# A change to a kernel

A Trainium2 kernel in raw Bass. Each change is traced through the code before it is run; then its result is given, and at the end why.

## The inputs

From the reference program:

~~~python
kernel_name = 'mk_decoder_preln_d2_seqx_r8_535db0'
~~~

The reference program's inputs, by name, type and shape:

~~~text
x: float32 [8, 128, 256]
ctx_2048: float32 [8, 128, 256]
L0_attn_W_down_kv: float32 [64, 256]
L0_attn_b_down_kv: float32 [64]
L0_attn_W_up_k: float32 [128, 64]
L0_attn_b_up_k: float32 [128]
L0_attn_W_up_v: float32 [128, 64]
L0_attn_b_up_v: float32 [128]
L0_attn_W_down_q: float32 [64, 256]
L0_attn_b_down_q: float32 [64]
L0_attn_W_up_q: float32 [128, 64]
L0_attn_b_up_q: float32 [128]
L0_attn_W_qr: float32 [1024, 64]
L0_attn_b_qr: float32 [1024]
L0_attn_W_kr: float32 [64, 256]
L0_attn_b_kr: float32 [64]
L0_attn_W_fc: float32 [256, 128]
L0_attn_b_fc: float32 [256]
L0_xattn_Wq: float32 [256, 256]
L0_xattn_Wk: float32 [256, 256]
L0_xattn_Wv: float32 [256, 256]
L0_ffn_factors: float32 [8, 256, 256]
L0_ffn_bias: float32 [256]
L1_attn_w_i: float32 [256, 256]
L1_attn_w_f: float32 [256, 256]
L1_attn_w_g: float32 [256, 256]
L1_attn_w_o: float32 [256, 256]
L1_attn_s_i: float32 [256]
L1_attn_s_f: float32 [256]
L1_attn_s_g: float32 [256]
L1_attn_s_o: float32 [256]
L1_attn_g_norm_w: float32 [256]
L1_xattn_Wq: float32 [256, 256]
L1_xattn_bq: float32 [256]
L1_xattn_Wkv: float32 [256, 512]
L1_xattn_bkv: float32 [512]
L1_xattn_Wp: float32 [256, 256]
L1_xattn_bp: float32 [256]
L1_ffn_w_router: float32 [64, 256]
L1_ffn_w_gate: float32 [64, 256, 192]
L1_ffn_w_up: float32 [64, 256, 192]
L1_ffn_w_down: float32 [64, 192, 256]
L1_ffn_w_sh_gate: float32 [256, 192]
L1_ffn_w_sh_up: float32 [256, 192]
L1_ffn_w_sh_down: float32 [192, 256]
~~~

## The kernel

This version passes the check below. Parts that the changes do not touch are left out, as marked.

~~~python
from contextlib import ExitStack
import concourse.bass as bass
from concourse import mybir
F32 = mybir.dt.float32
BF16 = mybir.dt.bfloat16
U16 = mybir.dt.uint16
U32 = mybir.dt.uint32
ALU = mybir.AluOpType
ACT = mybir.ActivationFunctionType
AX = mybir.AxisListType
P = 128
NT = 8
D = 256
KT = D // P
TOK = NT * P
BANK = 512
MAGIC = 12582912.0
LN255 = 5.541263545158426
AH, ROPE, AC = 16, 64, 8
A_SCALE = 1.0 / (16 + 64) ** 0.5
BH, BD = 32, 8
EH, ED = 16, 16
NE, TOPK, CAP, HID = 64, 4, 32, 192
NG = NE // 4
PAIR = 2 * 2 * 2 * HID + 3 * D
W_COLS = {}
# ... lines 27 to 32 left out
W_ALL = _at
B_COLS = {}
# ... lines 35 to 39 left out
B_ALL = _at
R_COLS = {}
# ... lines 42 to 45 left out
R_ALL = _at
C_COLS = {}
# ... lines 48 to 52 left out
C_ALL = _at
def program(nc, x, ctx_in, w256, w64, wup, wfc, bcol, brow, cst, factors, experts, shdown, out):
    with ExitStack() as ctx:
        def sb(name, shape, dt=F32):
            return ctx.enter_context(nc.sbuf_tensor(name, shape, dt))
        sems = {}
        def S(name):
            if name not in sems:
                sems[name] = ctx.enter_context(nc.semaphore(name))
            return sems[name]
# ... lines 63 to 66 left out
        W = sb("W", [P, KT, W_ALL])
# ... lines 68 to 76 left out
        ARENA = 32 * 1024
        ar = sb("ar", [P, ARENA])
        place = [0]
        def take(cols, dt=F32, shape=None, **kw):
            n = cols if dt == F32 else (cols + 1) // 2
            v = ar[:, place[0]:place[0] + n]
            place[0] += n
            assert place[0] <= ARENA, place[0]
            if dt != F32:
                v = v.bitcast(dt)
            return v.rearrange(shape, **kw) if shape else v
        ps = ctx.enter_context(nc.psum_tensor("ps", [P, 8 * BANK], F32))
        def bank(i, n=1):
            return ps[:, i * BANK:(i + n) * BANK]
        def w(name, kt, a=0, b=None):
            at, n = W_COLS[name]
            return W[:, kt, at + a:at + (n if b is None else b)]
        def bcol_(name, i=0):
            return bc[:, B_COLS[name][0] + i:B_COLS[name][0] + i + 1]
        def row(name):
            at, n = R_COLS[name]
            return br[:, at:at + n]
        def const(name):
            at, n = C_COLS[name]
            return cs[:, at:at + n]
        ident = const("id")
        def tok(t, n=1):
            return slice(t * P, (t + n) * P)
# ... lines 105 to 129 left out
        b_ss = take(2 * NT * BH, shape="p (s n) -> p s n", s=2)
        b_qT = take(KT * TOK, shape="p (k n) -> p k n", k=KT)
        b_kT = take(KT * TOK, shape="p (k n) -> p k n", k=KT)
        b_kM = take(KT * 4 * TOK, shape="p (k j n) -> p k j n", k=KT, j=4)
        b_v = take(NT * BH * 32, shape="p (t h d) -> p t h d", t=NT, h=BH)
        b_oT = take(2 * 512, shape="p (b n) -> p b n", b=2)
# ... lines 136 to 139 left out
        place[0] = 0
        d_f = take(KT * TOK, shape="p (k n) -> p k n", k=KT)
        d_n = take(KT * TOK, shape="p (k n) -> p k n", k=KT)
        d_i = take(KT * TOK, shape="p (k n) -> p k n", k=KT)
        d_g = take(KT * TOK, shape="p (k n) -> p k n", k=KT)
        d_u = take(KT * TOK, shape="p (k n) -> p k n", k=KT)
        d_h = take(KT * TOK, shape="p (k n) -> p k n", k=KT)
        d_sc = take(8)
        d_r = take(3 * NT, shape="p (s n) -> p s n", s=3)
        d_y = take(2 * D, shape="p (s n) -> p s n", s=2)
        place[0] = 0
        e_k4T = take(8 * TOK, BF16, "p (i n) -> p i n", i=8)
        e_q4T = take(2 * 8 * TOK, BF16, "p (s i n) -> p s i n", s=2, i=8)
        e_v = take(NT * D, BF16, "p (t d) -> p t d", t=NT)
        e_u = take(3 * 1024, U16, "p (b n) -> p b n", b=3)
# ... lines 155 to 161 left out
        e_sum = take(NT * EH)
        e_rd = take(EH)
        e_wp = take(KT * D, shape="p (k n) -> p k n", k=KT)
        e_oT = take(2 * KT * P, shape="p (b k n) -> p b k n", b=2, k=KT)
        e_end = place[0]
        e_kf = take(NT * D)
        e_r = take(NT * D)
        e_k4 = take(NT * 1024, BF16, "p (t h r d) -> p t h r d", t=NT, h=EH, r=4)
        e_vi = take(KT * TOK, BF16, "p (k n) -> p k n", k=KT)
        e_vf = take(KT * TOK, shape="p (k n) -> p k n", k=KT)
        e_qf = take(2 * D, shape="p (b d) -> p b d", b=2)
        place[0] = 0
        xg = take(2 * (D + NE), shape="p (b d) -> p b d", b=2)
        xgT = take(2 * D, shape="p (b k n) -> p b k n", b=2, k=KT)
        sg = take(2 * HID, shape="p (b d) -> p b d", b=2)
        hg = take(2 * D, shape="p (b d) -> p b d", b=2)
        hgT = take(2 * D, shape="p (b k n) -> p b k n", b=2, k=2)
        yg = take(2 * D, shape="p (b d) -> p b d", b=2)
        f_to = take(2 * TOK, shape="p (b n) -> p b n", b=2)
        f_num = take(TOK)
        f_wG = take(NT * NE, shape="p (t e) -> p t e", t=NT)
        f_mask = take(NT * 64, BF16, "p (t e) -> p t e", t=NT)
        f_Rb = take(NT * 64, BF16, "p (t e) -> p t e", t=NT)
        f_utb = take(P, BF16)
        f_oneb = take(P, BF16)
        f_pw = take(8, shape="p (b n) -> p b n", b=2)
        f_last = place[0]
        f_oh = take(NT * 4 * 64, shape="p (t k e) -> p t k e", t=NT, k=4)
        f_cmp = take(NT * 2048, BF16, "p (t g e c) -> p t g e c", t=NT, g=NG, c=CAP)
        f_rc = take(2048, BF16, "p (g e c) -> p g e c", g=NG, c=CAP)
        f_end = place[0]
        SLOTS = (ARENA - f_last) // PAIR // 2 * 2
        slots = [ar[:, ARENA - (i + 1) * PAIR:ARENA - i * PAIR] for i in range(SLOTS)]
        EARLY = (ARENA - e_end) // PAIR
        MID = (ARENA - max(e_end, f_end)) // PAIR if f_end > e_end else (ARENA - f_end) // PAIR
        assert EARLY <= MID < SLOTS
        lg = sb("lg", [P, NT, NE])
        mx = sb("mx", [P, NT, 8])
        ix = sb("ix", [P, NT, 8], U32)
        ixf = sb("ixf", [P, NT, 8])
        wsm = sb("wsm", [P, 2, NT])
        pw = sb("pw", [P, NG])
        tokr = sb("tokr", [P, NG])
        tokf = sb("tokf", [P, NG])
        toki = sb("toki", [P, NG], U32)
        shd = sb("shd", [P, 2, D])
        h_dram = nc.dram_tensor("h_dram", (TOK, D + NE), F32, kind="Internal").ap()
        LNS = 6
        ROUND = 3
        block = ctx.enter_context(nc.Block())
        def head_of(g, j):
            return 2 * j + g % 2 + 8 * (g // 2)
        def on_scalar(n):
            return n % 2 == 1
        def e_turned(eng, n):
            eng.wait_ge(S("E_uTP"), n + 1)
            if n >= 3:
                eng.wait_ge(S("E_oP"), n - 2)
            o, i = e_uT[:, n % 3, :, :].rearrange("p k n -> p (k n)"), bank(6).bitcast(U16)
            if on_scalar(n):
                eng.activation(o, i, ACT.Copy).then_inc(S("E_uT"), 1)
            else:
                eng.tensor_copy(o, i).then_inc(S("E_uT"), 1)
        @block.sync
        def _(sp):
            sp.dma_start(xs[:], x.rearrange("t p d -> p t d")).then_inc(S("x_in"), 16)
            sp.dma_start(ctxr, ctx_in.rearrange("t p d -> p t d")).then_inc(S("ctx_in"), 16)
            sp.dma_start(cs[:], cst).then_inc(S("cst_in"), 16)
            sp.dma_start(bc[:], bcol).then_inc(S("bc_in"), 16)
            n = W_COLS["bq"][0]
            sp.dma_start(W[:, :, 0:n], w256[:, :, 0:n]).then_inc(S("wA_in"), 16)
            sp.dma_start(br[:], brow.partition_broadcast(P)).then_inc(S("br_in"), 16)
            sp.wait_ge(S("ctxT"), 4)
            sp.dma_start(w64s, w64).then_inc(S("wA2_in"), 16)
            sp.dma_start(wups, wup).then_inc(S("wA2_in"), 16)
            sp.dma_start(wfcs, wfc).then_inc(S("wA2_in"), 16)
            sp.dma_start(W[:, :, n:W_ALL], w256[:, :, n:W_ALL]).then_inc(S("wB_in"), 16)
            sp.dma_start(shd[:], shdown).then_inc(S("shd_in"), 16)
            sp.wait_ge(S("A_x"), NT)
            sp.dma_start(fac, factors).then_inc(S("fac_in"), 16)
            sp.wait_ge(S("E_k4T"), 8)
            sp.wait_ge(S("E_q4T"), NT)
            sp.wait_ge(S("E_v"), 2)
            for i in range(EARLY):
                sp.dma_start(slots[i], experts[i]).then_inc(S(f"slot{i // 2}"), 16)
            sp.wait_ge(S("ln_row"), NT * LNS)
            h_rows = h_dram.rearrange("(t p) d -> p t d", p=P)
            sp.dma_start(h_rows[:, :, 0:D], hrow[:]).then_inc(S("h_out"), 16)
            for i in range(EARLY, MID):
                sp.dma_start(slots[i], experts[i]).then_inc(S(f"slot{i // 2}"), 16)
            sp.wait_ge(S("F_wG"), 1)
            sp.dma_start(h_rows[:, :, D:D + NE], f_wG).then_inc(S("h_out"), 16)
            sp.wait_ge(S("F_tokP"), 1)
            for i in range(MID, SLOTS):
                sp.dma_start(slots[i], experts[i]).then_inc(S(f"slot{i // 2}"), 16)
            for g in range(NG):
                for i in range(SLOTS + 2 * g, min(SLOTS + 2 * g + 2, NE // 2)):
                    if i % 2 == 0:
                        sp.wait_ge(S("F_yP"), g + 1)
                    sp.dma_start(slots[i % SLOTS], experts[i]).then_inc(S(f"slot{i % SLOTS // 2}"), 16)
            for t in range(NT):
                sp.wait_ge(S("F_x"), t // 2 + 1)
                sp.dma_start(out[t], xs[:, t, :]).then_inc(S("out"), 16)
            sp.wait_ge(S("out"), 16 * NT)
        @block.gpsimd
        def _(pool):
            pool.memset(eps[:, 0:1], 1e-5).then_inc(S("eps"), 1)
            pool.memset(eps[:, 1:2], 1e-6).then_inc(S("eps"), 1)
            pool.wait_ge(S("ctxT"), 4)
            pool.memset(a_v, 0.0).then_inc(S("A_v0"), 1)
            pool.wait_ge(S("A_v0"), 1)
            pool.memset(a_v[:, :, :, AC:AC + 1], 1.0).then_inc(S("A_v0"), 1)
            pool.wait_ge(S("A_kc"), 2)
            pool.wait_ge(S("cst_in"), 16)
            for j in range(4):
                pool.tensor_scalar(a_kc[:, j, :], a_kcr, const("mask")[:, j:j + 1], None,
                                   ALU.mult).then_inc(S("A_kM"), 1)
            for n in range(16):
                c, j = n // 8, n % 8
                pool.wait_ge(S("A_t"), 2 * (n + 1))
                if c == 1:
                    pool.wait_ge(S("A_S"), 2 * 4)
                b = (n % 2) * 2
                pool.tensor_tensor(a_q[:, j, :], a_t1[:, b, :], a_t1[:, b + 1, :], ALU.add).then_inc(S("A_q"), 1)
            pool.wait_ge(S("br_in"), 16)
            for t in range(NT):
                pool.tensor_tensor(xs[:, t, :], xs[:, t, :], row("fc"), ALU.add).then_inc(S("A_xb"), 1)
            pool.wait_ge(S("A_x"), NT)
            pool.memset(b_v, 0.0).then_inc(S("B_v0"), 1)
            pool.wait_ge(S("B_v0"), 1)
            pool.memset(b_v[:, :, :, BD:BD + 1], 1.0).then_inc(S("B_v0"), 1)
            pool.wait_ge(S("B_kT"), 4)
            for k in range(KT):
                for j in range(4):
                    pool.tensor_scalar(b_kM[:, k, j, :], b_kT[:, k, :], const("mask")[:, j:j + 1], None,
                                       ALU.mult).then_inc(S("B_kM"), 1)
            pool.wait_ge(S("fac_in"), 16)
            for r in range(1, 8):
                if r > 1:
                    pool.wait_ge(S("C_fac"), r - 1)
                pool.tensor_tensor(fac[:, 0, :], fac[:, 0, :], fac[:, r, :], ALU.add).then_inc(S("C_fac"), 1)
            pool.wait_ge(S("D_x"), NT)
            pool.memset(e_k4[:, :, :, 3, :], 0.0).then_inc(S("E_0"), 1)
            pool.wait_ge(S("E_0"), 1)
            for s in range(2):
                if s:
                    pool.wait_ge(S("E_0"), 2)
                r = slice(64 * (1 - s), 64 * (1 - s) + 64)
                pool.memset(e_q4T[r, s, :, :], 0.0).then_inc(S("E_0"), 1)
            pool.wait_ge(S("E_x"), NT)
            pool.iota(f_rc, [[0, NG], [0, 4], [1, CAP]], base=0, channel_multiplier=0,
                      allow_small_or_imprecise_dtypes=True).then_inc(S("F_num"), 1)
            pool.wait_ge(S("F_num"), 1)
            pool.iota(f_num, [[1, TOK]], base=0, channel_multiplier=0,
                      allow_small_or_imprecise_dtypes=True).then_inc(S("F_num"), 1)
            pool.wait_ge(S("F_toki"), 1)
            pool.wait_ge(S("h_out"), 32)
            for g in range(NG):
                if g >= 2:
                    pool.wait_ge(S("F_xgP"), g - 1)
                    pool.wait_ge(S("F_pw"), g - 1)
                pool.indirect_dma_start(xg[:, g % 2, :], None, h_dram,
                                        bass.IndirectOffsetOnAxis(ap=toki[:, g:g + 1], axis=0)
                                        ).then_inc(S(f"F_xg{g % 2}"), 16)
        @block.tensor
        def _(pe):
            def mm(o, l, r, start=True, stop=True, **kw):
                return pe.matmul(o, l, r, start=start, stop=stop, **kw)
            def to_columns(src, n, wait):
                for c in range(2):
                    for t in range(4 * c, 4 * c + 4):
                        wait(t)
                        for k in range(KT):
                            i = pe.transpose(bank(2 * c + k)[:, tok(t % 4)], src[:, t, k * P:(k + 1) * P], ident)
                            if t % 4 == 3:
                                i.then_inc(S(n), 1)
            def norm_columns(k):
                def wait(t):
                    pe.wait_ge(S("ln_row"), NT * k + t + 1)
                to_columns(hrow if k != ROUND else hrow, "ln_T", wait)
            pe.wait_ge(S("cst_in"), 16)
            pe.wait_ge(S("ctx_in"), 16)
            to_columns(ctxr, "ctx_P", lambda t: None)
            pe.wait_ge(S("ctxT"), 4)
            norm_columns(0)
            pe.wait_ge(S("wA_in"), 16)
            pe.wait_ge(S("hT"), 4)
            def columns(name, a, b, src, c, o, n=None):
                for k in range(KT):
                    i = mm(o, w(name, k, a, b), src[:, k, 512 * c:512 * c + 512], k == 0, k == KT - 1)
                if n:
                    i.then_inc(S(n), 1)
# ... lines 354 to 373 left out
            def rotated(c):
                for j in range(8):
                    n = 8 * c + j
                    b = 2 * (n % 2)
                    if n >= 2:
                        pe.wait_ge(S("A_t"), 2 * (n - 1))
                    mm(bank(b), w64s[0:64, tok(j)], a_cq[0:64, 512 * c:512 * c + 512]).then_inc(S("A_qP"), 1)
                    mm(bank(b + 1), w64s[64:128, tok(j)], a_cq[64:128, 512 * c:512 * c + 512],
                       tile_position=(64, 0)).then_inc(S("A_qP"), 1)
# ... lines 383 to 396 left out
            def a_turn(b, u):
                pe.wait_ge(S("A_p"), 2 * b + u + 1)
                for g in (2 * u, 2 * u + 1):
                    n = 4 * b + g
                    if n >= 2:
                        pe.wait_ge(S("A_pT"), n - 1)
                    for j in range(4):
                        i = pe.transpose(bank(g % 2)[:, tok(j)], a_p[:, b % 2, 4 * g + j, :], ident)
                    i.then_inc(S("A_pTP"), 1)
            def a_values(b):
                if b > 0:
                    pe.wait_ge(S("A_oT"), b)
                for g in range(4):
                    pe.wait_ge(S("A_pT"), 4 * b + g + 1)
                    for j in range(4):
                        i = mm(bank(2)[32 * j:32 * j + 32, tok(g)], a_v[:, b, head_of(g, j), :],
                               a_pT[:, g, tok(j)], tile_position=(0, 32 * j))
                i.then_inc(S("A_oP"), 1)
            def a_out1(b):
                pe.wait_ge(S("A_oT"), b + 1)
                if b > 0:
                    pe.wait_ge(S("A_o2T"), b)
                for g in range(4):
                    i = pe.transpose(bank(3)[:, tok(g)], a_oT[:, tok(g)], ident)
                i.then_inc(S("A_o1P"), 1)
            def a_out2(b):
                pe.wait_ge(S("A_o"), b + 1)
                pe.transpose(bank(3)[:, 0:P], a_o, ident).then_inc(S("A_o2P"), 1)
            for half in range(2):
                if half == 1:
# ... lines 427 to 474 left out
            def b_scores(n):
                t, f, u = n // 4, n // 2 % 2, n % 2
                if n >= 2:
                    pe.wait_ge(S("B_e"), n - 1)
                for j in range(4):
                    for g in (2 * u, 2 * u + 1):
                        r = slice(32 * g, 32 * g + 32)
                        i = mm(bank(g)[:, tok(j)], b_kM[r, f, j, tok(t)], b_qT[r, f, tok(t)],
                               tile_position=(32 * g, 0))
                i.then_inc(S("B_S"), 1)
            def b_values(n):
                t, f, u = n // 4, n // 2 % 2, n % 2
                m = n // 2
                pe.wait_ge(S("B_e"), n + 1)
                if u == 0 and m >= 2:
                    pe.wait_ge(S("B_oT"), m - 1)
                for g in (2 * u, 2 * u + 1):
                    for j in range(4):
                        i = mm(bank(4 + m % 2)[32 * j:32 * j + 32, tok(g)], b_v[:, t, 16 * f + 4 * g + j, :],
                               b_e[:, n % 4, 4 * (g % 2) + j, :], tile_position=(0, 32 * j))
                i.then_inc(S("B_oP"), 1)
            def b_out(m):
                pe.wait_ge(S("B_oT"), m + 1)
                if m >= 2:
                    pe.wait_ge(S("B_o"), m - 1)
                for g in range(4):
                    i = pe.transpose(bank(6 + m % 2)[:, tok(g)], b_oT[:, m % 2, tok(g)], ident)
                i.then_inc(S("B_o1P"), 1)
# ... lines 503 to 571 left out
            def e_q_turn(t):
                pe.wait_ge(S("E_q4"), t + 1)
                if t >= 2:
                    pe.wait_ge(S("E_q4T"), t - 1)
                    pe.wait_ge(S("E_q4o"), t - 1)
                for i8 in range(8):
                    i = pe.transpose(bank(6 + t % 2).bitcast(BF16)[:, tok(i8)],
                                     e_q4[:, t % 2, 2 * i8:2 * i8 + 2, :, :].rearrange("p h r d -> p (h r d)"), idb[:])
                i.then_inc(S("E_q4TP"), 1)
# ... lines 581 to 591 left out
            def e_scores(n):
                t, h = n // EH, n % EH
                if n >= 3:
                    pe.wait_ge(S("E_u"), n - 2)
                for c in range(2):
                    i = mm(bank(2 * (n % 3) + c), e_q4T[:, h % 2, h // 2, tok(t)],
                           e_k4T[:, h // 2, 512 * c:512 * c + 512])
                i.then_inc(S("E_S"), 1)
            def e_turn(n):
                pe.wait_ge(S("E_u"), n + 1)
                if n >= 1:
                    pe.wait_ge(S("E_uT"), n)
                for k in range(NT):
                    i = pe.transpose(bank(6).bitcast(BF16)[:, tok(k)], e_u[:, n % 3, tok(k)].bitcast(BF16), idb[:])
                i.then_inc(S("E_uTP"), 1)
            def e_values(n):
                t, h = n // EH, n % EH
                pe.wait_ge(S("E_uT"), n + 1)
                if h == 0 and t > 0:
                    pe.wait_ge(S("E_o"), t)
                for k in range(NT):
                    i = mm(bank(7)[:, ED * h:ED * h + ED], e_uT[:, n % 3, k, :], e_v[:, k, ED * h:ED * h + ED],
                           k == 0, k == NT - 1)
                i.then_inc(S("E_oP"), 1)
            N = NT * EH
# ... lines 617 to 628 left out
            def e_project(t):
                pe.wait_ge(S("E_oT"), t + 1)
                if t >= 2:
                    pe.wait_ge(S("E_x"), t - 1)
                for k in range(KT):
                    i = mm(bank(2 + t % 2)[:, 0:D], e_oT[:, t % 2, k, :], e_wp[:, k, :], k == 0, k == 1)
                i.then_inc(S("E_P"), 1)
            for t in range(NT):
                if t >= 2:
                    pe.wait_ge(S("E_oT"), t - 1)
                for k in range(KT):
                    i = pe.transpose(bank(t % 2)[:, tok(k)], hrow[:, t, k * P:(k + 1) * P], ident)
                i.then_inc(S("E_oTP"), 1)
                if t >= 1:
# ... lines 643 to 651 left out
            def shared_up(t):
                if t >= 2:
                    pe.wait_ge(S("F_hh"), t - 1)
                for k in range(KT):
                    i = mm(bank(t % 2)[:, 0:2 * HID], hT[:, k, tok(t)], w("sgu", k), k == 0, k == 1)
                i.then_inc(S("F_shP"), 1)
            def turn_hidden(n):
                pe.wait_ge(S("F_hh"), n + 1)
                if n:
                    pe.wait_ge(S("F_hT"), n)
                for k in range(2):
                    i = pe.transpose(bank(2)[:, tok(k)], hg[:, n % 2, k * P:(k + 1) * P], ident)
                i.then_inc(S("F_hTP"), 1)
                pe.wait_ge(S("F_hT"), n + 1)
            def to_stream(t):
                return bank(4 + t // 2)[:, (t % 2) * D:(t % 2) * D + D]
            def shared_down(t):
                turn_hidden(t)
                b = t % 2
                mm(to_stream(t), hgT[:, b, 0, :], shd[:, 0, :], t % 2 == 0, False, skip_group_check=True)
                mm(to_stream(t), hgT[0:64, b, 1, :], shd[0:64, 1, :], False, False, skip_group_check=True)
            shared_up(0)
            for t in range(NT):
                if t + 1 < NT:
                    shared_up(t + 1)
                shared_down(t)
                if t == 1:
                    pe.wait_ge(S("F_mask"), NT)
                    pe.wait_ge(S("F_cb"), 2)
                    for a in range(NT):
                        for b in range(a + 1):
                            i = mm(bank(3)[:, 64 * a:64 * a + 64], f_oneb if b < a else f_utb, f_mask[:, b, :],
                                   b == 0, b == a)
                    i.then_inc(S("F_RP"), 1)
            pe.wait_ge(S("F_cmp"), NT)
            for g in range(NG):
                for t in range(NT):
                    i = mm(bank(3)[:, 2 * g:2 * g + 1],
                           f_cmp[:, t, g, :, :].rearrange("p e c -> p (e c)"), f_oneb[:, 0:1],
                           t == 0, t == NT - 1)
            i.then_inc(S("F_tokP"), 1)
            def x_turn(g):
                pe.wait_ge(S(f"F_xg{g % 2}"), 16 * (g // 2 + 1))
                if g >= 1:
                    pe.wait_ge(S("F_xgT"), g)
                for k in range(KT):
                    i = pe.transpose(bank(2)[:, tok(2 + k)], xg[:, g % 2, k * P:(k + 1) * P], ident)
                i.then_inc(S("F_xgP"), 1)
            def experts_up(g):
                pe.wait_ge(S("F_xgT"), g + 1)
                if g >= 2:
                    pe.wait_ge(S("F_hh"), NT + g - 1)
                pe.wait_ge(S(f"slot{2 * g % SLOTS // 2}"), 32 * (2 * g // SLOTS + 1))
                for k in range(KT):
                    for e in range(4):
                        s = slots[(2 * g + e // 2) % SLOTS]
                        at = (e % 2) * 4 * HID + k * 2 * HID
                        i = mm(bank(g % 2)[32 * e:32 * e + 32, 0:2 * HID], xgT[:, g % 2, k, 32 * e:32 * e + 32],
                               s[:, at:at + 2 * HID], k == 0, k == 1, tile_position=(0, 32 * e),
                               skip_group_check=True)
                i.then_inc(S("F_upP"), 1)
            def experts_down(g):
                turn_hidden(NT + g)
                if g >= 2:
                    pe.wait_ge(S("F_y"), g - 1)
                if g == 0:
                    pe.wait_ge(S("F_toki"), 1)
                b = (NT + g) % 2
                o = bank(3)[:, (g % 2) * D:(g % 2) * D + D]
                for e in range(4):
                    s = slots[(2 * g + e // 2) % SLOTS]
                    at = 8 * HID + (e % 2) * D
                    mm(o[32 * e:32 * e + 32, 0:D], hgT[:, b, 0, 32 * e:32 * e + 32], s[:, at:at + D], True, False,
                       tile_position=(0, 32 * e), skip_group_check=True)
                for e in range(4):
                    s = slots[(2 * g + e // 2) % SLOTS]
                    r = slice(64 * (e % 2), 64 * (e % 2) + 64)
                    at = 8 * HID + 2 * D
                    i = mm(o[32 * e:32 * e + 32, 0:D], hgT[r, b, 1, 32 * e:32 * e + 32], s[r, at:at + D], False, True,
                           tile_position=(64 * (e % 2), 32 * e), skip_group_check=True)
                i.then_inc(S("F_yP"), 1)
            def to_tokens(g):
                pe.wait_ge(S("F_y"), g + 1)
                pe.wait_ge(S("F_to"), g + 1)
                for t in range(NT):
                    i = mm(to_stream(t), f_to[:, g % 2, tok(t)], yg[:, g % 2, :], False, g == NG - 1,
                           skip_group_check=True)
                    if g == NG - 1 and t % 2:
                        i.then_inc(S("F_allP"), 1)
                i.then_inc(S("F_toP"), 1) if g < NG - 1 else None
            x_turn(0)
            experts_up(0)
            for g in range(NG):
                if g + 1 < NG:
                    x_turn(g + 1)
                    experts_up(g + 1)
                if g >= 1:
                    to_tokens(g - 1)
                experts_down(g)
            to_tokens(NG - 1)
        @block.scalar
        def _(act):
            def copy(o, i, n, scale=1.0):
                return act.activation(o, i, ACT.Copy, scale=scale).then_inc(S(n), 1)
            def norm_sd(k):
                act.wait_ge(S("ln_mv"), NT * (k + 1))
                act.activation(sd[:], mv[:, :, 1], ACT.Sqrt, bias=eps[:, 0:1]).then_inc(S("ln_sd"), 1)
            def norm_T(k):
                for n in (0, 2):
                    act.wait_ge(S("ln_T"), 4 * k + n + 1)
                    c = n // 2
                    copy(hT[:, 0, 512 * c:512 * c + 512], bank(n), "hT")
            act.wait_ge(S("eps"), 2)
            for n in (0, 2):
                act.wait_ge(S("ctx_P"), n + 1)
                copy(ctxT[:, 0, 512 * (n // 2):512 * (n // 2) + 512], bank(n), "ctxT")
            norm_sd(0)
            norm_T(0)
# ... lines 770 to 783 left out
            def a_exp(b, u):
                act.wait_ge(S("A_nm"), 2 * b + u + 1)
                if b >= 2:
                    act.wait_ge(S("A_pTP"), 4 * (b - 2) + 2 * u + 2)
                for g in (2 * u, 2 * u + 1):
                    for j in range(4):
                        h = 4 * g + j
                        i = act.activation(a_p[:, b % 2, h, :], bank(4 + g)[:, tok(j)], ACT.Exp,
                                           bias=a_nm[:, b, h:h + 1])
                i.then_inc(S("A_p"), 1)
            def a_pT_copy(b, g):
                act.wait_ge(S("A_pTP"), 4 * b + g + 1)
                if b > 0:
                    act.wait_ge(S("A_oP"), b)
                copy(a_pT[:, g, :], bank(g % 2), "A_pT")
            for b in range(NT):
                a_exp(b, 0)
# ... lines 801 to 813 left out
            def b_part(s, t, ready, done):
                act.wait_ge(S(ready), t + 1)
                n = NT * s + t
                act.activation(b_raw[:, s, t, :], bank(4 + t % 4)[:, 0:D], ACT.Copy)
                if n >= 4:
                    act.wait_ge(S("B_ss"), n - 3)
                act.activation(b_sq[:, n % 4, :], bank(4 + t % 4)[:, 0:D], ACT.Square).then_inc(S(done), 1)
# ... lines 821 to 843 left out
            def d_out(buf, k, c):
                return buf[:, k, 512 * c:512 * c + 512]
# ... lines 846 to 863 left out
            for i8 in range(8):
                act.wait_ge(S("E_k4TP"), i8 + 1)
                copy(e_k4T[:, i8, :], bank(6 + i8 % 2).bitcast(BF16), "E_k4T")
            norm_sd(4)
            norm_T(4)
            for t in range(NT):
                act.wait_ge(S("E_q4TP"), t + 1)
                copy(e_q4T[0:64, 0, :, tok(t)],
                     bank(6 + t % 2).bitcast(BF16)[0:64].rearrange("p (i n) -> p i n", i=8), "E_q4T")
            for n in range(NT * EH):
# ... lines 874 to 877 left out
                act.activation(e_u[:, n % 3, :], bank(2 * (n % 3), 2), ACT.Exp, bias=e_bi[:, n:n + 1],
                               scale=e_sq[:, t, h:h + 1], accum_out=e_sum[:, n:n + 1]).then_inc(S("E_u"), 1)
                if n >= 1 and on_scalar(n - 1):
                    e_turned(act, n - 1)
            if on_scalar(NT * EH - 1):
                e_turned(act, NT * EH - 1)
            for t in range(NT):
                act.wait_ge(S("E_oTP"), t + 1)
                if t >= 2:
                    act.wait_ge(S("E_P"), t - 1)
                copy(e_oT[:, t % 2, :, :], bank(t % 2)[:, 0:D].rearrange("p (k n) -> p k n", k=KT), "E_oT")
            norm_sd(5)
            norm_T(5)
            act.wait_ge(S("F_df"), 1)
            act.activation(f_wG, f_wG, ACT.Exp).then_inc(S("F_ex"), 1)
            def x_T(g):
                act.wait_ge(S("F_xgP"), g + 1)
                if g >= 2:
                    act.wait_ge(S("F_upP"), g - 1)
                copy(xgT[:, g % 2, :, :], bank(2)[:, D:2 * D].rearrange("p (k n) -> p k n", k=KT), "F_xgT")
            def y_rows(g):
                act.wait_ge(S("F_yP"), g + 1)
                if g >= 2:
                    act.wait_ge(S("F_toP"), g - 1)
                copy(yg[:, g % 2, :], bank(3)[:, (g % 2) * D:(g % 2) * D + D], "F_y")
            for n in range(NT + NG):
                if n == NT:
                    x_T(0)
                if n < NT:
                    act.wait_ge(S("F_shP"), n + 1)
                    b = bank(n % 2)
                else:
                    act.wait_ge(S("F_upP"), n - NT + 1)
                    b = bank((n - NT) % 2)
                if n >= 2:
                    act.wait_ge(S("F_hh"), n - 1)
                act.activation(sg[:, n % 2, :], b[:, 0:HID], ACT.Silu).then_inc(S("F_silu"), 1)
                if n >= NT and n - NT + 1 < NG:
                    x_T(n - NT + 1)
                if n >= NT + 1:
                    y_rows(n - NT - 1)
            y_rows(NG - 1)
        @block.vector
        def _(dve):
            step = [0]
            def link(i):
                step[0] += 1
                i.then_inc(S("dve_step"), 1)
                dve.wait_ge(S("dve_step"), step[0])
            def norm(k):
                for t in range(NT):
                    i = dve.bn_stats(st[:, t, :], xs[:, t, :])
                link(i)
                for t in range(NT):
# ... lines 932 to 953 left out
            dve.wait_ge(S("cst_in"), 16)
            dve.tensor_copy(idb[:], ident)
            for n in (1, 3):
                dve.wait_ge(S("ctx_P"), n + 1)
# ... lines 958 to 962 left out
            def table(name, n=4):
                return const(name).unsqueeze(1).to_broadcast([P, n, P])
            def rows4(v):
                return v.rearrange("p (b n) -> p b n", b=4)
# ... lines 967 to 1002 left out
            def a_out_T(b):
                dve.wait_ge(S("A_oP"), b + 1)
                if b > 0:
                    dve.wait_ge(S("A_o1P"), b)
                dve.tensor_copy(a_oT, bank(2)).then_inc(S("A_oT"), 1)
            def a_out(b):
                dve.wait_ge(S("A_o1P"), b + 1)
                o = bank(3).rearrange("p (h d) -> p h d", d=32)
                link(dve.reciprocal(a_rd, o[:, :, AC]))
                dve.tensor_tensor(a_o.rearrange("p (h d) -> p h d", d=AC), o[:, :, 0:AC],
                                  a_rd.unsqueeze(2).to_broadcast([P, AH, AC]), ALU.mult).then_inc(S("A_o"), 1)
                dve.wait_ge(S("A_o2P"), b + 1)
                dve.tensor_copy(a_o2T[:, tok(b)], bank(3)[:, 0:P]).then_inc(S("A_o2T"), 1)
# ... lines 1016 to 1057 left out
            def b_turn(m):
                dve.wait_ge(S("B_oP"), 2 * m + 2)
                if m >= 2:
                    dve.wait_ge(S("B_o1P"), m - 1)
                dve.tensor_copy(b_oT[:, m % 2, :], bank(4 + m % 2)).then_inc(S("B_oT"), 1)
            def b_norm(m):
                t, f = m // 2, m % 2
                dve.wait_ge(S("B_o1P"), m + 1)
                o = bank(6 + m % 2).rearrange("p (h d) -> p h d", d=32)
                link(dve.reciprocal(b_rd[:, m % 2, :], o[:, :, BD]))
                dve.tensor_tensor(b_o[:, m % 2, :].rearrange("p (h d) -> p h d", d=BD), o[:, :, 0:BD],
                                  b_rd[:, m % 2, :].unsqueeze(2).to_broadcast([P, 16, BD]),
                                  ALU.mult).then_inc(S("B_o"), 1)
                dve.wait_ge(S("B_o"), m + 1)
                v = xs[:, t, f * P:(f + 1) * P]
                dve.tensor_tensor(v, v, b_o[:, m % 2, :], ALU.add).then_inc(S("B_x"), 1)
# ... lines 1074 to 1120 left out
            dve.tensor_scalar(d_r[:, 0, :], bank(0)[:, 0:2 * NT].rearrange("p (t s) -> p t s", s=2)[:, :, 0],
                              1.0 / D, None, ALU.mult).then_inc(S("D_ms"), 1)
            dve.wait_ge(S("D_sd"), 1)
            link(dve.reciprocal(d_r[:, 2, :], d_r[:, 1, :]))
# ... lines 1125 to 1131 left out
            def by_head(v):
                return v.rearrange("p (h d) -> p h d", d=ED)
# ... lines 1134 to 1141 left out
            def over(v):
                return v.unsqueeze(2).to_broadcast([P, NT * EH, ED])
# ... lines 1144 to 1157 left out
            for k in range(KT):
                link(dve.tensor_scalar(e_vf[:, k, :], e_vf[:, k, :], e_sv[:, 4 + k:5 + k], MAGIC, ALU.mult, ALU.add))
                dve.tensor_scalar(e_vi[:, k, :], e_vf[:, k, :], MAGIC, None, ALU.subtract).then_inc(S("E_vi"), 1)
                dve.tensor_scalar(e_wp[:, k, :], w("ep", k), e_sv[:, 2 + k:3 + k], None,
                                  ALU.mult).then_inc(S("E_wp"), 1)
# ... lines 1163 to 1167 left out
            def e_q_odd(t):
                dve.wait_ge(S("E_q4TP"), t + 1)
                dve.tensor_copy(e_q4T[64:128, 1, :, tok(t)], bank(6 + t % 2).bitcast(BF16)[64:128].rearrange(
                    "p (i n) -> p i n", i=8)).then_inc(S("E_q4o"), 1)
# ... lines 1172 to 1195 left out
            def e_max(n):
                t, h = n // EH, n % EH
                dve.wait_ge(S("E_S"), n + 1)
                link(dve.tensor_reduce(e_nm[:, n:n + 1], bank(2 * (n % 3), 2), AX.X, ALU.max, negate=True))
                dve.tensor_scalar(e_bi[:, n:n + 1], e_nm[:, n:n + 1], e_sq[:, t, h:h + 1], LN255, ALU.mult,
                                  ALU.add).then_inc(S("E_bi"), 1)
            def e_norm(t):
                dve.wait_ge(S("E_oP"), EH * (t + 1))
                link(dve.reciprocal(e_rd, e_sum[:, t * EH:(t + 1) * EH]))
                dve.tensor_tensor(by_head(hrow[:, t, :]), by_head(bank(7)[:, 0:D]),
                                  e_rd.unsqueeze(2).to_broadcast([P, EH, ED]), ALU.mult).then_inc(S("E_o"), 1)
            N = NT * EH
# ... lines 1208 to 1221 left out
            norm(5)
            dve.tensor_copy(f_utb, const("ut")).then_inc(S("F_cb"), 1)
            dve.memset(f_oneb, 1.0).then_inc(S("F_cb"), 1)
            dve.wait_ge(S("F_lgP"), 1)
# ... lines 1226 to 1231 left out
            link(i)
            dve.tensor_tensor(f_wG, lg[:], mx[:, :, 0:1].to_broadcast([P, NT, NE]),
                              ALU.subtract).then_inc(S("F_df"), 1)
            link(dve.tensor_copy(ixf[:], ix[:]))
            for t in range(NT):
                i = dve.tensor_tensor(f_oh[:, t, :, :], const("iote").unsqueeze(1).to_broadcast([P, 4, NE]),
                                      ixf[:, t, 0:4].unsqueeze(2).to_broadcast([P, 4, NE]), ALU.is_equal)
            link(i)
            for t in range(NT):
                with nc.allow_low_precision("zeros and ones"):
                    dve.tensor_reduce(f_mask[:, t, :], f_oh[:, t, :, :].rearrange("p k e -> p e k"), AX.X,
                                      ALU.add).then_inc(S("F_mask"), 1)
            dve.wait_ge(S("F_ex"), 1)
            dve.wait_ge(S("F_mask"), NT)
            link(dve.tensor_tensor(f_wG, f_wG, f_mask, ALU.mult))
            link(dve.tensor_reduce(wsm[:, 0, :], f_wG, AX.X, ALU.add))
            link(dve.reciprocal(wsm[:, 1, :], wsm[:, 0, :]))
            dve.tensor_tensor(f_wG, f_wG, wsm[:, 1, :].unsqueeze(2).to_broadcast([P, NT, NE]),
                              ALU.mult).then_inc(S("F_wG"), 1)
            def hidden(n):
                dve.wait_ge(S("F_silu"), n + 1)
                if n >= 2:
                    dve.wait_ge(S("F_hTP"), n - 1)
                b = bank(n % 2)
                dve.tensor_tensor(hg[:, n % 2, 0:HID], sg[:, n % 2, :], b[:, HID:2 * HID], ALU.mult)
                dve.tensor_tensor(hg[:, n % 2, HID:D], sg[:, n % 2, P:HID], b[:, HID + P:2 * HID],
                                  ALU.mult).then_inc(S("F_hh"), 1)
            def hidden_T(n):
                dve.wait_ge(S("F_hTP"), n + 1)
                dve.tensor_copy(hgT[:, n % 2, :, :], bank(2)[:, 0:D].rearrange("p (k n) -> p k n",
                                                                               k=2)).then_inc(S("F_hT"), 1)
            def ranks():
                dve.wait_ge(S("F_RP"), 1)
                with nc.allow_low_precision("whole numbers up to 64"):
                    i = dve.tensor_scalar(f_Rb, bank(3).rearrange("p (t e) -> p t e", t=NT), 64.0, None, ALU.min)
                link(i)
                dve.wait_ge(S("F_num"), 1)
                for t in range(NT):
                    r = f_Rb[:, t, :].rearrange("p (g e) -> p g e", e=4).unsqueeze(3).to_broadcast([P, NG, 4, CAP])
                    dve.tensor_tensor(f_cmp[:, t, :, :, :], r, f_rc, ALU.is_le).then_inc(S("F_cmp"), 1)
            for t in range(NT):
                hidden(t)
                hidden_T(t)
                if t == 1:
                    ranks()
            dve.wait_ge(S("F_tokP"), 1)
            link(dve.tensor_copy(tokr[:], bank(3)[:, 0:2 * NG].rearrange("p (g s) -> p g s", s=2)[:, :, 0]))
            link(dve.tensor_scalar(tokf[:], tokr[:], float(TOK - 1), None, ALU.min))
            dve.tensor_copy(toki[:], tokf[:]).then_inc(S("F_toki"), 1)
            dve.wait_ge(S("F_num"), 2)
            for g in range(NG):
                hidden(NT + g)
                hidden_T(NT + g)
                dve.wait_ge(S(f"F_xg{g % 2}"), 16 * (g // 2 + 1))
                link(dve.tensor_tensor(f_pw[:, g % 2, :], xg[:, g % 2, D + 4 * g:D + 4 * g + 4], const("pm"), ALU.mult))
                dve.tensor_reduce(pw[:, g:g + 1], f_pw[:, g % 2, :], AX.X, ALU.add).then_inc(S("F_pw"), 1)
                dve.wait_ge(S("F_pw"), g + 1)
                if g >= 2:
                    dve.wait_ge(S("F_toP"), g - 1)
                dve.tensor_scalar(f_to[:, g % 2, :], f_num, tokr[:, g:g + 1], pw[:, g:g + 1], ALU.is_equal,
                                  ALU.mult).then_inc(S("F_to"), 1)
            for b in range(NT // 2):
                dve.wait_ge(S("F_allP"), b + 1)
                v = xs[:, 2 * b:2 * b + 2, :].rearrange("p t d -> p (t d)")
                dve.tensor_tensor(v, v, bank(4 + b), ALU.add).then_inc(S("F_x"), 1)
def _tables():
    import numpy as np
    theta = (1.0 / 10000.0 ** (np.arange(0, ROPE, 2, dtype=np.float32) / np.float32(ROPE))).astype(np.float32)
    ang = np.arange(P, dtype=np.float32)[:, None] * theta[None, :]
    c = np.repeat(np.sin(ang), 2, axis=-1).T.astype(np.float32)
    s = np.repeat(np.cos(ang), 2, axis=-1).T.astype(np.float32)
    s[0::2] *= -1
    c, s = np.concatenate([c, c]), np.concatenate([s, s])
    k = np.float32(A_SCALE)
    mask = (np.arange(P)[:, None] // 8 % 4 == np.arange(4)[None, :]).astype(np.float32)
    pm = (np.arange(P)[:, None] // CAP == np.arange(4)[None, :]).astype(np.float32)
    iote = np.broadcast_to(np.arange(NE, dtype=np.float32), (P, NE))
    return np.ascontiguousarray(np.concatenate(
        [np.eye(P, dtype=np.float32), np.triu(np.ones((P, P), np.float32)), c * k, s * k, c, s, mask, pm, iote,
         np.ones((P, 1), np.float32)], axis=1))
def kernel(**inputs):
# ... lines 1313 to 1316 left out
    def rows(m):
        return m.reshape(KT, P, -1).transpose(1, 0, 2)
# ... lines 1319 to 1338 left out
    def column(v, n=1):
        return v.reshape(n, -1).T
# ... lines 1341 to 1363 left out
    args = [nc.dram_tensor(k, v.shape, F32, kind="ExternalInput").ap() for k, v in arrays.items()]
    args.append(nc.dram_tensor("out_0", (NT, P, D), F32, kind="ExternalOutput").ap())
# ... lines 1366 to 1369 left out
~~~

## The check

Each version is built for the chip and then run in the instruction-level simulator with its race detector on. The run must end, and the outputs must be finite and agree with the reference within bounds. A version can fail by a data race, a semaphore race, a deadlock, NaN or inf, wrong values, a read of memory that it has not written, or a refusal by the build. The simulator fills memory that was never written with NaN and refuses most reads of bytes that still belong to an earlier tile. The race detector takes semaphore waits and drains, with what follows from them, as order. Queue order serves between TensorE's matmuls and transposes, except in the row-tile case below; on another engine it does not order a compute instruction's write after an earlier compute instruction's read, whatever the distance. It also counts as data races, when nothing orders them, two engines on one PSUM bank and 32-partition quadrant, reads included; two matmuls from different row tiles of one tiling mode into one bank and quadrant; and two Pool instructions in which different Q7 cores both read or both write the same 16 partitions, the cores being counted from each operand's start partition. A wait on an engine's compute instruction covers its earlier compute instructions. Most reads of SBUF or PSUM bytes last written under another tensor's name are refused, padding included.

## Change 1, to the kernel above

~~~diff
--- before.py
+++ after.py
@@ -171,13 +171,13 @@
         e_vf = take(KT * TOK, shape="p (k n) -> p k n", k=KT)
         e_qf = take(2 * D, shape="p (b d) -> p b d", b=2)
         place[0] = 0
-        xg = take(2 * (D + NE), shape="p (b d) -> p b d", b=2)
-        xgT = take(2 * D, shape="p (b k n) -> p b k n", b=2, k=KT)
+        xg = take(4 * (D + NE), shape="p (b d) -> p b d", b=4)
+        xgT = take(3 * D, shape="p (b k n) -> p b k n", b=3, k=KT)
         sg = take(2 * HID, shape="p (b d) -> p b d", b=2)
         hg = take(2 * D, shape="p (b d) -> p b d", b=2)
         hgT = take(2 * D, shape="p (b k n) -> p b k n", b=2, k=2)
         yg = take(2 * D, shape="p (b d) -> p b d", b=2)
-        f_to = take(2 * TOK, shape="p (b n) -> p b n", b=2)
+        f_to = take(3 * TOK, shape="p (b n) -> p b n", b=3)
         f_num = take(TOK)
         f_wG = take(NT * NE, shape="p (t e) -> p t e", t=NT)
         f_mask = take(NT * 64, BF16, "p (t e) -> p t e", t=NT)
@@ -317,12 +317,12 @@
             pool.wait_ge(S("F_toki"), 1)
             pool.wait_ge(S("h_out"), 32)
             for g in range(NG):
-                if g >= 2:
-                    pool.wait_ge(S("F_xgP"), g - 1)
-                    pool.wait_ge(S("F_pw"), g - 1)
-                pool.indirect_dma_start(xg[:, g % 2, :], None, h_dram,
+                if g >= 4:
+                    pool.wait_ge(S("F_xgP"), g - 3)
+                    pool.wait_ge(S("F_pw"), g - 3)
+                pool.indirect_dma_start(xg[:, g % 4, :], None, h_dram,
                                         bass.IndirectOffsetOnAxis(ap=toki[:, g:g + 1], axis=0)
-                                        ).then_inc(S(f"F_xg{g % 2}"), 16)
+                                        ).then_inc(S(f"F_xg{g % 4}"), 16)
         @block.tensor
         def _(pe):
             def mm(o, l, r, start=True, stop=True, **kw):
@@ -662,11 +662,10 @@
                 for k in range(2):
                     i = pe.transpose(bank(2)[:, tok(k)], hg[:, n % 2, k * P:(k + 1) * P], ident)
                 i.then_inc(S("F_hTP"), 1)
-                pe.wait_ge(S("F_hT"), n + 1)
             def to_stream(t):
                 return bank(4 + t // 2)[:, (t % 2) * D:(t % 2) * D + D]
             def shared_down(t):
-                turn_hidden(t)
+                pe.wait_ge(S("F_hT"), t + 1)
                 b = t % 2
                 mm(to_stream(t), hgT[:, b, 0, :], shd[:, 0, :], t % 2 == 0, False, skip_group_check=True)
                 mm(to_stream(t), hgT[0:64, b, 1, :], shd[0:64, 1, :], False, False, skip_group_check=True)
@@ -674,7 +673,9 @@
             for t in range(NT):
                 if t + 1 < NT:
                     shared_up(t + 1)
-                shared_down(t)
+                turn_hidden(t)
+                if t:
+                    shared_down(t - 1)
                 if t == 1:
                     pe.wait_ge(S("F_mask"), NT)
                     pe.wait_ge(S("F_cb"), 2)
@@ -683,6 +684,7 @@
                             i = mm(bank(3)[:, 64 * a:64 * a + 64], f_oneb if b < a else f_utb, f_mask[:, b, :],
                                    b == 0, b == a)
                     i.then_inc(S("F_RP"), 1)
+            shared_down(NT - 1)
             pe.wait_ge(S("F_cmp"), NT)
             for g in range(NG):
                 for t in range(NT):
@@ -691,11 +693,11 @@
                            t == 0, t == NT - 1)
             i.then_inc(S("F_tokP"), 1)
             def x_turn(g):
-                pe.wait_ge(S(f"F_xg{g % 2}"), 16 * (g // 2 + 1))
+                pe.wait_ge(S(f"F_xg{g % 4}"), 16 * (g // 4 + 1))
                 if g >= 1:
                     pe.wait_ge(S("F_xgT"), g)
                 for k in range(KT):
-                    i = pe.transpose(bank(2)[:, tok(2 + k)], xg[:, g % 2, k * P:(k + 1) * P], ident)
+                    i = pe.transpose(bank(2)[:, tok(2 + k)], xg[:, g % 4, k * P:(k + 1) * P], ident)
                 i.then_inc(S("F_xgP"), 1)
             def experts_up(g):
                 pe.wait_ge(S("F_xgT"), g + 1)
@@ -706,12 +708,12 @@
                     for e in range(4):
                         s = slots[(2 * g + e // 2) % SLOTS]
                         at = (e % 2) * 4 * HID + k * 2 * HID
-                        i = mm(bank(g % 2)[32 * e:32 * e + 32, 0:2 * HID], xgT[:, g % 2, k, 32 * e:32 * e + 32],
+                        i = mm(bank(g % 2)[32 * e:32 * e + 32, 0:2 * HID], xgT[:, g % 3, k, 32 * e:32 * e + 32],
                                s[:, at:at + 2 * HID], k == 0, k == 1, tile_position=(0, 32 * e),
                                skip_group_check=True)
                 i.then_inc(S("F_upP"), 1)
             def experts_down(g):
-                turn_hidden(NT + g)
+                pe.wait_ge(S("F_hT"), NT + g + 1)
                 if g >= 2:
                     pe.wait_ge(S("F_y"), g - 1)
                 if g == 0:
@@ -734,17 +736,20 @@
                 pe.wait_ge(S("F_y"), g + 1)
                 pe.wait_ge(S("F_to"), g + 1)
                 for t in range(NT):
-                    i = mm(to_stream(t), f_to[:, g % 2, tok(t)], yg[:, g % 2, :], False, g == NG - 1,
+                    i = mm(to_stream(t), f_to[:, g % 3, tok(t)], yg[:, g % 2, :], False, g == NG - 1,
                            skip_group_check=True)
                     if g == NG - 1 and t % 2:
                         i.then_inc(S("F_allP"), 1)
                 i.then_inc(S("F_toP"), 1) if g < NG - 1 else None
             x_turn(0)
+            x_turn(1)
             experts_up(0)
             for g in range(NG):
+                if g + 2 < NG:
+                    x_turn(g + 2)
                 if g + 1 < NG:
-                    x_turn(g + 1)
                     experts_up(g + 1)
+                turn_hidden(NT + g)
                 if g >= 1:
                     to_tokens(g - 1)
                 experts_down(g)
@@ -892,9 +897,9 @@
             act.activation(f_wG, f_wG, ACT.Exp).then_inc(S("F_ex"), 1)
             def x_T(g):
                 act.wait_ge(S("F_xgP"), g + 1)
-                if g >= 2:
-                    act.wait_ge(S("F_upP"), g - 1)
-                copy(xgT[:, g % 2, :, :], bank(2)[:, D:2 * D].rearrange("p (k n) -> p k n", k=KT), "F_xgT")
+                if g >= 3:
+                    act.wait_ge(S("F_upP"), g - 2)
+                copy(xgT[:, g % 3, :, :], bank(2)[:, D:2 * D].rearrange("p (k n) -> p k n", k=KT), "F_xgT")
             def y_rows(g):
                 act.wait_ge(S("F_yP"), g + 1)
                 if g >= 2:
@@ -903,6 +908,7 @@
             for n in range(NT + NG):
                 if n == NT:
                     x_T(0)
+                    x_T(1)
                 if n < NT:
                     act.wait_ge(S("F_shP"), n + 1)
                     b = bank(n % 2)
@@ -912,8 +918,8 @@
                 if n >= 2:
                     act.wait_ge(S("F_hh"), n - 1)
                 act.activation(sg[:, n % 2, :], b[:, 0:HID], ACT.Silu).then_inc(S("F_silu"), 1)
-                if n >= NT and n - NT + 1 < NG:
-                    x_T(n - NT + 1)
+                if n >= NT and n - NT + 2 < NG:
+                    x_T(n - NT + 2)
                 if n >= NT + 1:
                     y_rows(n - NT - 1)
             y_rows(NG - 1)
@@ -1279,17 +1285,21 @@
             link(dve.tensor_scalar(tokf[:], tokr[:], float(TOK - 1), None, ALU.min))
             dve.tensor_copy(toki[:], tokf[:]).then_inc(S("F_toki"), 1)
             dve.wait_ge(S("F_num"), 2)
+            def place_weights(g):
+                dve.wait_ge(S(f"F_xg{g % 4}"), 16 * (g // 4 + 1))
+                link(dve.tensor_tensor(f_pw[:, g % 2, :], xg[:, g % 4, D + 4 * g:D + 4 * g + 4], const("pm"), ALU.mult))
+                dve.tensor_reduce(pw[:, g:g + 1], f_pw[:, g % 2, :], AX.X, ALU.add).then_inc(S("F_pw"), 1)
+                dve.wait_ge(S("F_pw"), g + 1)
+                if g >= 3:
+                    dve.wait_ge(S("F_toP"), g - 2)
+                dve.tensor_scalar(f_to[:, g % 3, :], f_num, tokr[:, g:g + 1], pw[:, g:g + 1], ALU.is_equal,
+                                  ALU.mult).then_inc(S("F_to"), 1)
+            place_weights(0)
             for g in range(NG):
                 hidden(NT + g)
                 hidden_T(NT + g)
-                dve.wait_ge(S(f"F_xg{g % 2}"), 16 * (g // 2 + 1))
-                link(dve.tensor_tensor(f_pw[:, g % 2, :], xg[:, g % 2, D + 4 * g:D + 4 * g + 4], const("pm"), ALU.mult))
-                dve.tensor_reduce(pw[:, g:g + 1], f_pw[:, g % 2, :], AX.X, ALU.add).then_inc(S("F_pw"), 1)
-                dve.wait_ge(S("F_pw"), g + 1)
-                if g >= 2:
-                    dve.wait_ge(S("F_toP"), g - 1)
-                dve.tensor_scalar(f_to[:, g % 2, :], f_num, tokr[:, g:g + 1], pw[:, g:g + 1], ALU.is_equal,
-                                  ALU.mult).then_inc(S("F_to"), 1)
+                if g + 1 < NG:
+                    place_weights(g + 1)
             for b in range(NT // 2):
                 dve.wait_ge(S("F_allP"), b + 1)
                 v = xs[:, 2 * b:2 * b + 2, :].rearrange("p t d -> p (t d)")
~~~

### Trace

1. Hunks in order.
 - Arena: `xg` goes from 2 to 4 buffers, `xgT` from 2 to 3, `f_to` from 2 to 3. Everything after them shifts, and `SLOTS`, `MID` and `EARLY` depend on the layout.
 - Pool: gathers rotate over 4 buffers and semaphores `F_xg0..3`; the waits start at g = 4 with g - 3.
 - PE `turn_hidden`: the trailing `pe.wait_ge(S("F_hT"), n + 1)` goes.
 - PE shared loop: `shared_down` runs one tile late and waits `F_hT` itself; the last one follows the loop.
 - PE `x_turn`, `experts_up`, `to_tokens`: new indices; `experts_down` waits `F_hT` in place of its `turn_hidden` call.
 - PE expert loop: `x_turn` runs two ahead, `turn_hidden(NT + g)` stands before `to_tokens(g - 1)`. Bank 2 is involved.
 - ACT: `x_T` uses `g % 3`, waits `F_upP` g - 2, and runs two ahead.
 - DVE: `place_weights` runs one group ahead, with `f_to` mod 3 and `F_toP` g - 2.

2. Space. PAIR = 8·192 + 768 = 2304 columns. The old `f_last` is 640+512+384+512+512+512+2048+1024+512+256+256+64+64+8 = 7304; the new one is 7304 + 640 + 256 + 1024 = 9224. SLOTS: 25464 // 2304 = 11, giving 10, before; 23544 // 2304 = 10, giving 10, after. The lowest slot starts at 32768 - 23040 = 9728, above 9224.
 `f_end` adds 2048 + 8192 + 1024: 18568 before, 20488 after. MID is 6 before and 12280 // 2304 = 5 after. Does `assert EARLY <= MID < SLOTS` hold? EARLY is at most 5 if `e_end` exceeds 18944. The printed E takes give 14848 + 1168 = 16016. The lines between are left out; the buffers used as `e_uT` (1536) and `e_q4` (1024), with `e_nm`, `e_bi` and `e_sq` (128 each), would bring it to 18960 if they stand there. That suggests EARLY = 5, but the left-out lines decide it.

3. Slot 5 now loads after `F_tokP`, at columns 18944 to 21248, over the ends of `f_cmp` and `f_rc`. `F_tokP` follows PE's `pe.wait_ge(S("F_cmp"), NT)` and PE's reads of `f_cmp`, so this overwrite is ordered. `slot2` still needs both DMAs for its 32.

4. Gathers. g = 4 writes `xg[:, 0]` and increments `F_xg0` after `F_xgP` >= 1 and `F_pw` >= 1. Both follow the waits for `F_xg0` >= 16 on PE and DVE and the reads of buffer 0. A middle trip, g = 9, waits for 6: `x_turn(5)` and the read of `xg` in `place_weights(5)` are done. g = 15 waits for 12, covering group 11. Neither a data race nor a semaphore race appears here.

5. Shared phase. Does `hidden_T(n)` overwrite `hgT[:, n % 2]` while `shared_down(n - 2)` reads it? PE issues `shared_down(n - 2)` at t = n - 1, before `turn_hidden(n)`, and DVE waits `F_hTP` n + 1. For n = 2: `shared_down(0)` is in trip 1 and `turn_hidden(2)` in trip 2. MATMULs complete in program order, so that is covered. Bank 2: `turn_hidden(n)` waits `F_hT` n, so the DVE read of turn n - 1 has ended. `shared_down(7)` waits `F_hT` 8 before any `x_turn`, so bank 2 is quiet at the start of the expert phase.

6. Expert phase, PE in order:
 - `x_turn(0)`: `F_xgP` 1.
 - `x_turn(1)`: after `F_xgT` >= 1; `F_xgP` 2.
 - `experts_up(0)`: after `F_xgT` >= 1; `F_upP` 1.
 - g = 0: `x_turn(2)` after `F_xgT` >= 2, writing `bank(2)[:, tok(2 + k)]`, `F_xgP` 3; `experts_up(1)` after `F_xgT` >= 2; `turn_hidden(8)` after `F_hh` >= 9 and `F_hT` >= 8, writing `bank(2)[:, tok(k)]`.
 ACT in order: `x_T(0)`, `x_T(1)`, silu n = 8 (`F_silu` 9), `x_T(2)`, then silu n = 9.

7. Question: is ACT's `x_T(2)`, which reads `bank(2)[:, D:2 * D]`, finished before `turn_hidden(8)` writes bank 2? PE's waits there are `F_hh` >= 9 and `F_hT` >= 8. `F_hh` 9 comes from DVE `hidden(8)`, which waits `F_silu` 9. That silu precedes `x_T(2)` on ACT, and covering earlier instructions does not reach later ones. `experts_up(1)` waits only `F_xgT` 2, which is `x_T(1)`. In the other direction, `x_T(2)` waits `F_xgP` >= 3, which `x_turn(2)` sets before `turn_hidden(8)`; there is no `F_upP` wait for g = 2. Nothing orders the two. The columns are disjoint, 0..255 against 256..511, but the bank and all four quadrants are shared. By the Trainium skill's PSUM page a TensorE write and a ScalarE read in one bank and quadrant collide even at different columns.

8. Did the old loop close this? It ran `x_turn(g + 1)`, then `experts_up(g + 1)` with `F_xgT` >= g + 2, so that copy had landed before the transposes of the hidden rows. In the new loop `experts_up(g + 1)` still waits g + 2 while the newest turn is g + 2, whose copy is number g + 3. A middle trip, g = 5: `x_turn(7)`, `experts_up(6)` with `F_xgT` >= 7, `turn_hidden(13)`, while `x_T(7)` gives `F_xgT` 8. The gap recurs through g = 13; at g = 14 no new turn is issued and `experts_up(15)` waits 16.
 DVE's `hidden_T(8)` also reads bank 2 after `F_hTP` 9, with nothing ordering it against `x_T(2)`, a second pair on the same bank.

9. The rest. `x_turn(3)` follows `experts_down(0)`, which waits `F_hT` 9, so that DVE read is safe. `x_T(3)` waits `F_upP` 1, freeing `xgT[:, 0]`. `place_weights(3)` waits `F_toP` 1, freeing `f_to[:, 0]`. For deadlock: `place_weights(3)` follows `hidden(10)`, which needs `experts_up(2)` in PE trip 1; `to_tokens(0)` in the same trip needs `F_y` 1, and `y_rows(0)` on ACT follows `x_T(3)`, fed by `x_turn(3)` earlier in that trip. There is no cycle, and the last trip adds no turns.

10. Weighing. The missing order on bank 2 between `x_T(g + 2)` and `turn_hidden(NT + g)` holds on every schedule from g = 0. The only rival is the space assert, which depends on left-out lines and looks satisfied. No wait cycle or stale value comes earlier. The forecast is a data race reported as a PSUM bank conflict between TensorE and ScalarE.

Verdict before the run: it fails with a data race (chance of passing: 4 in 100).

### Result

The version failed with a data race.

~~~text
PsumBankConflict: PSUM bank conflict (core 0): PE WRITE(ps) and the earlier Activation READ(ps) both use PSUM bank 2, partitions 0-31, and nothing orders them: the earlier instruction is Activation instruction #501 and engine PE is only synchronized with Activation instructions through #500.
Prior Instruction I-7180 : ACT Activation wait:S[F_xgP]>=3 out=[dt.float32@ar_set+1792:[[32768, 128], [1, 256]]] in=[dt.float32@ps_set+1280:[[4096, 128], [1, 256]], 0, 1, 0] func=ActivationFunctionType.Copy  update:S[F_xgT]++1
Current Instruction I-5438 :  PE Matmult wait:S[F_hT]>=8 out=[dt.float32@ps_set+1024:[[4096, 128], [1, 128]]] in=[dt.float32@cs_set:[[841, 128], [1, 128]], dt.float32@ar_set+2432:[[32768, 128], [1, 128]]] start_tensor_calc=True stop_tensor_calc=True is_transpose=True tile_size=(128, 128) tile_position=(0, 0) 
~~~

## Trying a fix

Step 7 found it: Activation #501 is `x_T(2)`, reading ps+1280 for `F_xgP` >= 3; PE's write at ps+1024 is `turn_hidden(8)`, `F_hT` >= 8, synchronized only through #500. Before each such turn, PE needs the newest `F_xgT`, g + 3 capped at NG; this also orders `hidden_T`.

~~~diff
--- before.py
+++ after.py
@@ -750,4 +750,5 @@
                 if g + 1 < NG:
                     experts_up(g + 1)
+                pe.wait_ge(S("F_xgT"), min(g + 3, NG))
                 turn_hidden(NT + g)
                 if g >= 1:
~~~

The wait puts `x_T(g + 2)` before the PE write and, through `F_hTP`, before DVE's read of bank 2. The copy needs `x_turn(g + 2)` and the silu fed by `experts_up(g)`, both already issued by PE, so no cycle appears; the cap fits the 16 copies. The next `x_turn` follows the `F_hT` wait in `experts_down`. Bank 3 stays guarded by `F_y` in `to_tokens`. Left-out lines could still hide a second fault, but the printed orders look complete. Chance of passing: 93 in 100.

The patched version passed the check.

The run confirms that the pair on bank 2 was the fault and that nothing hid behind it in the simulator; the patched version was not run on a chip. The patch cures the fault by order. It gives up the overlap of `turn_hidden(NT + g)` with the newest copy; at g = 14 and 15 `experts_up(15)` already ensures the count. Raising the `F_xgT` wait in `experts_up` would be another place.

## Why change 1 failed

The deciding rule is in the check and on the Trainium skill's PSUM page: a TensorE write and a ScalarE read of one bank and quadrant collide even at disjoint columns. Before the change the `F_xgT` wait in `experts_up(g + 1)` covered the newest turn. The page gives corrupted reads and status 1004 on trn2, so on a chip the run could end with that error and wrong values whenever the two accesses overlap in time.

The trace in hindsight. The forecast was right, by the real cause, and steps 7 and 8 decided it. Their waits and the gap from g = 0 through g = 13 recount correctly. Step 3 understates one overlap: slot 5 covers all of `f_rc` (19464 to 20488), whose last reads the same `F_cmp` wait orders. Step 2's EARLY = 5 rested on left-out lines, as it said; a simulated program shows only that the build got past the assert. Step 8's second pair, `hidden_T(8)` against `x_T(2)`, was unordered too, and the added `F_xgT` wait orders it. The patched version leaves the rotations of steps 4 and 9 alone, and its pass supports them for the simulator.

To carry over. When a pipeline is made one stage deeper, recount every wait that covered the newest copy out of a PSUM bank and quadrant that another engine also uses: a wait for group g + 1 no longer covers the read of group g + 2, and disjoint columns within the same quadrant do not help.
